# A change to a kernel

A Trainium2 kernel in Tile for eight cores. Each change is traced through the code before it is run; then its result is given, and at the end why.

## The inputs

From the reference program:

~~~python
kernel_name = 'mk_seq_preln_d1_jaxref_r8_403096'
~~~

The reference program's inputs, by name, type and shape, before any split over the cores:

~~~text
L0_attn_inputs: bfloat16 [8, 1024, 128]
L0_attn_ln_gamma: bfloat16 [128]
L0_attn_ln_beta: bfloat16 [128]
L0_attn_Wq: bfloat16 [16, 16]
L0_attn_bq: bfloat16 [16]
L0_attn_Wk: bfloat16 [16, 16]
L0_attn_bk: bfloat16 [16]
L0_attn_Wv: bfloat16 [16, 16]
L0_attn_bv: bfloat16 [16]
L0_attn_Wp: bfloat16 [16, 16]
L0_attn_u_bias: bfloat16 [8, 16]
L0_attn_v_bias: bfloat16 [8, 16]
L0_attn_Wo: bfloat16 [128, 128]
L0_attn_bo: bfloat16 [128]
L0_ffn_Wr1: bfloat16 [128, 64]
L0_ffn_br1: bfloat16 [64]
L0_ffn_ln_scale: bfloat16 [64]
L0_ffn_ln_bias: bfloat16 [64]
L0_ffn_Wr2: bfloat16 [64, 8]
L0_ffn_br2: bfloat16 [8]
L0_ffn_W1: bfloat16 [8, 128, 1024]
L0_ffn_b1: bfloat16 [8, 1024]
L0_ffn_W2: bfloat16 [8, 512, 128]
L0_ffn_b2: bfloat16 [8, 128]
~~~

## The kernel

This version passes the check below. Parts that the changes do not touch are left out, as marked.

~~~python
import math
import numpy as np
import concourse.bass as bass
import concourse.tile as tile
from concourse import mybir
BF = mybir.dt.bfloat16
F32 = mybir.dt.float32
AF = mybir.ActivationFunctionType
OP = mybir.AluOpType
AX = mybir.AxisListType
S, E, H, DH, NT = 1024, 128, 8, 16, 8
NEX, FF = 8, 512
ISC = 1.0 / math.sqrt(128.0)
NPRE = 4
BOUND2 = 64.0 * 75.0 * 75.0
def input_shard_spec():
    return {"L0_attn_inputs": (("core_a", "core_b", "hbm"), None, None)}
def _consts():
    import ml_dtypes
    bf = ml_dtypes.bfloat16
    p = np.arange(128)
    h, c = p // 16, p % 16
# ... lines 23 to 28 left out
        g, hl = divmod(h[i], 4)
# ... lines 30 to 39 left out
    M = (p[:, None] > p[None, :]).astype(float)
# ... lines 41 to 62 left out
    C = np.cos(w[:, None] * n)
    Sn = np.sin(w[:, None] * n)
    PE = np.where((p % 2 == 0)[:, None], Sn, C)[:, :1024]
    trig = np.stack([C[:, 1023::-1], Sn[:, 1023::-1], C[:, 1:1025], Sn[:, 1:1025], PE])
    return small.astype(bf), offs, trig.astype(bf), ident.astype(np.float32)
def kernel(tc, ins, outs):
    nc = tc.nc
    out = outs[0][:, :, :]
    I = {k.replace("L0_attn_", "a_").replace("L0_ffn_", "f_"): v[(slice(None),) * len(v.shape)] for k, v in ins.items()}
    V, A, G, T, SY = nc.vector, nc.scalar, nc.gpsimd, nc.tensor, nc.sync
# ... lines 73 to 75 left out
    id32_d = nc.inline_tensor(id32_np, name="cid32")
    from contextlib import ExitStack
    with ExitStack() as ctx:
        pool = ctx.enter_context(tc.sbuf_pool(name="pers", bufs=1))
        ps = ctx.enter_context(tc.psum_pool(name="ps", bufs=1))
        def sc(shape, dt=F32):
            return ps.tile(shape, dt, name="sc", tag="sc", bufs=2)
        def acc(shape, dt=F32):
            return ps.tile(shape, dt, name="acc", tag="acc", bufs=3)
        def cxt(shape, dt=F32):
            return ps.tile(shape, dt, name="cx", tag="cx", bufs=1)
        def t_(shape, dt, name):
            return pool.tile(shape, dt, name=name, tag=name)
        work = ctx.enter_context(tc.sbuf_pool(name="work", bufs=1))
        eps = t_([128, 4], F32, "eps")
        G.memset(eps[:, 0:1], 1e-10)
# ... lines 92 to 94 left out
        junk = t_([128, 8], F32, "junk")
        A.activation(out=junk[:, 0:1], in_=eps[:, 3:4], func=AF.Sqrt)
        x_sb = t_([128, NT, E], BF, "x_sb")
        xv = I["a_inputs"][0].rearrange("(h p t) e -> h p t e", h=2, p=128)
        for hf in range(2):
# ... lines 100 to 102 left out
        A.dma_start(out=cs[:, 0:256], in_=small_d[:, 0:256])
# ... lines 104 to 112 left out
        trigs = [work.tile([128, 1024], BF, name="trig%d" % i, tag="gg", bufs=4) for i in range(4)] + [t_([128, 1024], BF, "trig4")]
# ... lines 114 to 117 left out
        def con(n):
            o, w = offs[n]
            return cs[:, o:o + w]
        bvb = t_([128, 16], BF, "bvb")
        SY.dma_start(out=bvb[:], in_=I["a_bv"].partition_broadcast(128))
        bob = t_([128, 128], BF, "bob")
# ... lines 124 to 140 left out
        big = pool.tile([128, 16384 if NPRE > 2 else 8192], BF, name="w1r", tag="big", bufs=1)
# ... lines 142 to 150 left out
        def wexp(dst, i):
            G.tensor_tensor(out=dst, in0=bd3, in1=wrep[:, i, :].unsqueeze(1).broadcast_to([128, 8, 16]), op=OP.mult)
# ... lines 153 to 157 left out
        def ln_stats(src, t0, t1, st, mv):
            for t in range(t0, t1):
                V.bn_stats(out=st[:, t, :], in_=src[:, t, :])
            for t in range(t0, t1):
                V.bn_aggr(out=mv[:, t, :], in_=st[:, t, :])
# ... lines 163 to 165 left out
        zq = work.tile([128, 2048], BF, name="zq", tag="gT", bufs=3)
# ... lines 167 to 171 left out
        for hf in range(2):
# ... lines 173 to 188 left out
        A.activation(out=junk[:, 1:2], in_=r0[:, 7:8], func=AF.Exp)
# ... lines 190 to 192 left out
        V.tensor_copy(out=wpT[:], in_=wpT_ps[:])
# ... lines 194 to 196 left out
        tCA = work.tile([128, 1032], BF, name="tCA", tag="pt", bufs=8)
        tSA = work.tile([128, 1032], BF, name="tSA", tag="pt", bufs=8)
        tCB = work.tile([128, 1032], BF, name="tCB", tag="pt", bufs=8)
        tSB = work.tile([128, 1032], BF, name="tSB", tag="pt", bufs=8)
        G.memset(tCB[:, 1024:1032], 0.0)
        G.memset(tSB[:, 1024:1032], 0.0)
        QA = t_([128, 2, 1024], BF, "QA")
        QB = t_([128, 2, 1024], BF, "QB")
        K = t_([128, 2, 1032], BF, "K")
        G.memset(K[:, :, 1024:1032], 0.0)
        pbias = t_([128, 2, 2], F32, "pbias")
        def P(n, g):
            return con(n)[:, 128 * g:128 * g + 128]
        def wg(i, g):
            return wpad[:, i, 4 * g:4 * g + 4].rearrange("p h d -> p (h d)")
        H2 = [slice(0, 512), slice(512, 1024)]
        for sl in H2:
            qp = acc([128, 512])
            T.matmul(qp[:], lhsT=wbd[:, 0].rearrange("p h d -> p (h d)"), rhs=xnT[:, sl], start=True, stop=True)
            A.activation(out=qh[:, sl], in_=qp[:], func=AF.Identity, bias=colf[:, 6:7])
            ap_ = acc([128, 512])
            T.matmul(ap_[:], lhsT=wpT[:], rhs=qh[:, sl], start=True, stop=True)
            A.activation(out=a[:, sl], in_=ap_[:], func=AF.Copy)
            V.tensor_tensor(out=tCA[:, sl], in0=a[:, sl], in1=trigs[0][:, sl], op=OP.mult)
            V.tensor_tensor(out=tSA[:, sl], in0=a[:, sl], in1=trigs[1][:, sl], op=OP.mult)
        pb_ps = acc([128, 2, 2])
        for g in range(2):
            T.matmul(pb_ps[:, g, :], lhsT=P("P0", g), rhs=colb[:], start=(g == 0), stop=True, skip_group_check=True)
        V.tensor_copy(out=pbias[:], in_=pb_ps[:])
        for sl in H2:
            G.tensor_tensor(out=tSB[:, sl], in0=a[:, sl], in1=trigs[3][:, sl], op=OP.mult)
            V.tensor_tensor(out=tCB[:, sl], in0=a[:, sl], in1=trigs[2][:, sl], op=OP.mult)
        def projK(g, hf, eng=None):
            sl = H2[hf]
            kp = acc([128, 512])
            T.matmul(kp[:], lhsT=wg(1, g), rhs=xnT[:, sl], start=True, stop=False)
            T.matmul(kp[:], lhsT=P("P1", g), rhs=trigs[4][:, sl], start=False, stop=True)
            if eng is None:
                V.tensor_scalar(out=K[:, g, sl], in0=kp[:], scalar1=pbias[:, g, 1:2], scalar2=None, op0=OP.add)
            else:
                A.activation(out=K[:, g, sl], in_=kp[:], func=AF.Identity, bias=pbias[:, g, 1:2])
        def projQ(g, A_, hf, eng=None):
            sl = H2[hf]
            qp = acc([128, 512])
            rs = sl if A_ else slice(512 * hf + 1, 512 * hf + 513)
            T.matmul(qp[:], lhsT=wg(0, g), rhs=xnT[:, sl], start=True, stop=False)
            T.matmul(qp[:], lhsT=P("P1", g), rhs=(tCA if A_ else tCB)[:, rs], start=False, stop=False)
            T.matmul(qp[:], lhsT=P("P2" if A_ else "P2n", g), rhs=(tSA if A_ else tSB)[:, rs], start=False, stop=True)
            dst = (QA if A_ else QB)[:, g, sl]
            if eng is None:
                V.tensor_scalar(out=dst, in0=qp[:], scalar1=pbias[:, g, 0:1], scalar2=None, op0=OP.add)
            else:
                A.activation(out=dst, in_=qp[:], func=AF.Identity, bias=pbias[:, g, 0:1])
        for hf in range(2):
            projK(0, hf)
        for hf in range(2):
            projQ(0, False, hf, A)
        for hf in range(2):
            projQ(0, True, hf, A)
        Vt = t_([128, NT, 8, 32], BF, "Vt")
        Vs = t_([128, NT, 8, 16], BF, "Vs")
        G.memset(Vt[:], 0.0)
        G.memset(Vt[:, :, :, 16:17], 1.0)
        wv = wbd[:, 2].rearrange("p h d -> p (h d)")
        bv4 = bvb[:].unsqueeze(1).broadcast_to([128, 32, 16])
        def projV(s):
            for hf in range(2):
                vp = acc([128, 4, 128])
                for t in range(4):
                    if s == 0:
                        cl = xnT[:, 512 * hf + 128 * t:512 * hf + 128 * t + 128]
                    else:
                        cl = xnT[:, 512 * hf + t + 1:512 * hf + t + 510:4]
                    T.matmul(vp[:, t], lhsT=cl, rhs=wv, start=(t == 0), stop=True, skip_group_check=True)
                dst = Vt[:, 4 * hf:4 * hf + 4, :, 0:16] if s == 0 else Vs[:, 4 * hf:4 * hf + 4]
                V.tensor_tensor(out=dst.rearrange("p t h d -> p (t h) d"), in0=vp[:].rearrange("p t (h d) -> p (t h) d", h=8), in1=bv4, op=OP.add)
        projV(0)
        prod = t_([128, 2, 1024], BF, "prod")
        Es = t_([128, NT, 8], F32, "Es")
        xbo = t_([128, NT, 128], F32, "xbo")
        x2 = t_([128, NT, 128], F32, "x2")
        Mi = t_([128, 128], mybir.dt.int16, "Mi")
        V.tensor_copy(out=Mi[:], in_=con("M"))
        Mb = Mi[:].unsqueeze(1).broadcast_to([128, 4, 128])
        def superdiag():
            ep = acc([128, NT, 8])
            for g in range(2):
                V.tensor_tensor(out=prod[:, g], in0=QA[:, g], in1=K[:, g, 1:1025], op=OP.mult)
            for t in range(NT):
                o = 512 * (t // 4) + t % 4
                for g in range(2):
                    T.matmul(ep[:, t, 4 * g:4 * g + 4], lhsT=prod[:, g, o:o + 509:4], rhs=con("selE"), start=(t == 0 and g == 0), stop=True, skip_group_check=True)
            A.activation(out=Es[:], in_=ep[:], func=AF.Exp, scale=ISC)
            V.tensor_tensor(out=Es[:], in0=Es[:], in1=con("emask").rearrange("p (t h) -> p t h", t=NT), op=OP.mult)
            G.tensor_tensor(out=xbo[:], in0=x_sb[:], in1=bob[:].unsqueeze(1).broadcast_to([128, NT, 128]), op=OP.add)
        sqt = {}
        sqs = {}
        nrm = t_([128, 4], F32, "nrm")
        nr1 = t_([1, 4], F32, "nr1")
        flag = t_([1, 1], mybir.dt.int32, "flag")
        def bound_sq(i):
            src = [a[:, 0:1024], QA[:, 0], QA[:, 1], K[:, 0, 0:1024], K[:, 1, 0:1024]][i]
            if i % 2 == 0:
                sqt[i // 2] = work.tile([128, 2048], BF, name="sq", tag="gT", bufs=3)
            sqs[i] = sqt[i // 2][:, 1024 * (i % 2):1024 * (i % 2) + 1024]
            V.tensor_tensor(out=sqs[i], in0=src, in1=src, op=OP.mult)
        def bound_max():
            bp = acc([128, 3, 8, 8])
            for t in range(NT):
                for i in range(5):
                    o = ((i + 1) // 2, 4 * ((i + 1) % 2)) if i else (0, 0)
                    w = 4 if i else 8
                    T.matmul(bp[:, o[0], t, o[1]:o[1] + w], lhsT=sqs[i][:, 128 * t:128 * t + 128], rhs=con("selE") if i else con("sel8"),
                             start=(t == 0 and i == 0), stop=True, skip_group_check=True)
            V.tensor_reduce(out=nrm[:, 0:3], in_=bp[:].rearrange("p i t h -> p i (t h)"), op=OP.max, axis=AX.X)
            np_ = acc([1, 3, 128])
            for i in range(3):
                T.transpose(np_[:, i], nrm[:, i:i + 1], id32[:])
            V.tensor_reduce(out=nr1[:, 0:3], in_=np_[:], op=OP.max, axis=AX.X)
            V.tensor_tensor(out=nr1[:, 1:2], in0=nr1[:, 1:2], in1=nr1[:, 2:3], op=OP.mult)
            V.scalar_tensor_tensor(out=nr1[:, 3:4], in0=nr1[:, 0:1], scalar=8.0, in1=nr1[:, 1:2], op0=OP.mult, op1=OP.add)
            V.tensor_scalar(out=flag[:], in0=nr1[:, 3:4], scalar1=BOUND2, scalar2=None, op0=OP.is_le)
        w1p = t_([128, NEX, 2 * FF], BF, "w1p")
        def prep_w1(e, j):
            wp_ = acc([128, 512])
            T.matmul(wp_[:], lhsT=con("Mp"), rhs=w1[:, e, 512 * j:512 * j + 512], start=True, stop=True)
            V.tensor_copy(out=w1p[:, e, 512 * j:512 * j + 512], in_=wp_[:])
            if j == 1:
                SY.dma_start(out=w1p[0:1, e], in_=I["f_b1"][e:e + 1, :])
        def segs_of(qf, kt):
            d = kt - 4 * qf
            if 0 <= d < 4:
                sg = []
                if d > 0:
                    sg.append((QB, 0, 0, 128 * d))
                if d < 3:
                    sg.append((QA, 128 * d, 128 * (d + 1), 512 - 128 * (d + 1)))
                return sg, 384
            return [(QA if d < 0 else QB, 0, 0, 512)], 512
        pts = {}
        def score_item(qf, g, kt, pr):
            q0 = 512 * qf
            segs, n = segs_of(qf, kt)
            sp = sc([128, 2, 512])
            for si, (Qx, po, qo, w) in enumerate(segs):
                for j in range(2):
                    hl = 2 * pr + j
                    rr = slice(32 * hl, 32 * hl + 32)
                    T.matmul(sp[:, j, po:po + w], lhsT=K[rr, g, 128 * kt:128 * kt + 128], rhs=Qx[rr, g, q0 + qo:q0 + qo + w],
                             start=(si == 0), stop=True, skip_group_check=True)
            pt_ = work.tile([128, 1032], BF, name="pt", tag="pt", bufs=8)
            pt = pt_[:, 0:1024].rearrange("p (j q) -> p j q", j=2)
            A.activation(out=pt[:, :, 0:n], in_=sp[:, :, 0:n], func=AF.Exp, scale=ISC)
            qc = 128 * kt - 1 - q0
            if 0 <= qc < 512:
                V.memset(pt[0:1, :, qc:qc + 1], 0.0)
            pts[qf, g, kt, 2 * pr] = pt[:, 0]
            pts[qf, g, kt, 2 * pr + 1] = pt[:, 1]
        def diag_item(qf, g, hl):
            q0 = 512 * qf
            rr = slice(32 * hl, 32 * hl + 32)
            sb_ = acc([128, 4, 128])
            sa_ = acc([128, 4, 128])
            for tl, Qx in ((sb_, QB), (sa_, QA)):
                for t in range(4):
                    tt = slice(q0 + 128 * t, q0 + 128 * t + 128)
                    T.matmul(tl[:, t], lhsT=K[rr, g, tt], rhs=Qx[rr, g, tt], start=(t == 0), stop=True, skip_group_check=True)
            V.copy_predicated(out=sa_[:], mask=Mb, data=sb_[:])
            pt = work.tile([128, 4, 128], BF, name="ptd", tag="ptd", bufs=8)
            A.activation(out=pt[:], in_=sa_[:], func=AF.Exp, scale=ISC)
            G.affine_select(out=pt[:], in_=pt[:], pattern=[[0, 4], [-1, 128]], compare_op=OP.not_equal, fill=0.0, base=-1, channel_multiplier=1)
            pts[qf, g, "d", hl] = pt[:].rearrange("p t q -> p (t q)")
        cxs = {}
        cTs = {}
        def pv(qf, g, u, first, last):
            if first:
                cxs[qf, g] = cxt([128, 512])
            cx = cxs[qf, g]
            if u == "d":
                sgl = [(4 * qf + t, 128 * t, 128 * t, 128) for t in range(4)]
            else:
                sgl = [(u, po, qo, w) for (_, po, qo, w) in segs_of(qf, u)[0]]
            for si, (kt, po, qo, w) in enumerate(sgl):
                for hl in range(4):
                    T.matmul(cx[32 * hl:32 * hl + 32, qo:qo + w], lhsT=Vt[:, kt, 4 * g + hl, :], rhs=pts[qf, g, u, hl][:, po:po + w],
                             start=(first and si == 0), stop=last, skip_group_check=True)
            if last:
                if g == 0:
                    cTs[qf] = work.tile([128, 2, 512], BF, name="cT", tag="cT", bufs=2)
                V.tensor_copy(out=cTs[qf][:, g], in_=cx[:])
        cnT = [t_([128, 4, 128], BF, "cnT%d" % i) for i in range(2)]
        def post_a(qf):
            cT = cTs[qf]
            ts = slice(4 * qf, 4 * qf + 4)
            ctp = acc([128, 4, 8, 32], BF)
            for t in range(4):
                for g in range(2):
                    T.transpose(ctp[:, t, 4 * g:4 * g + 4].rearrange("p h d -> p (h d)"), cT[:, g, t:t + 509:4], ident)
            den = work.tile([128, 4, 8], F32, name="den", tag="den", bufs=2)
            V.tensor_tensor(out=den[:], in0=ctp[:, :, :, 16], in1=Es[:, ts], op=OP.add)
            V.reciprocal(out=den[:], in_=den[:])
            ev = work.tile([128, 4, 8, 16], F32, name="ev", tag="ev", bufs=2)
            G.tensor_tensor(out=ev[:].rearrange("p t h d -> p (t h) d"), in0=Vs[:, ts].rearrange("p t h d -> p (t h) d"),
                            in1=Es[:, ts].rearrange("p t h -> p (t h)").unsqueeze(2).broadcast_to([128, 32, 16]), op=OP.mult)
            V.tensor_tensor(out=ev[:].rearrange("p t h d -> p (t h) d"), in0=ctp[:, :, :, 0:16].rearrange("p t h d -> p (t h) d"),
                            in1=ev[:].rearrange("p t h d -> p (t h) d"), op=OP.add)
            cn = work.tile([128, 4, 128], BF, name="cn", tag="cn", bufs=2)
            V.tensor_tensor(out=cn[:].rearrange("p t (h d) -> p (t h) d", h=8), in0=ev[:].rearrange("p t h d -> p (t h) d"),
                            in1=den[:].rearrange("p t h -> p (t h)").unsqueeze(2).broadcast_to([128, 32, 16]), op=OP.mult)
            cnp = acc([128, 4, 128], BF)
            for t in range(4):
                T.transpose(cnp[:, t], cn[:, t], ident)
            V.tensor_copy(out=cnT[qf][:], in_=cnp[:])
# ... lines 410 to 412 left out
        V.tensor_copy(out=wr1f[:], in_=wr1[:])
        wr2 = t_([128, 2, 8], F32, "wr2")
        G.memset(wr2[:], 0.0)
        for i in range(2):
            V.tensor_scalar(out=wr2[64 * i:64 * i + 64, i], in0=wr2b[64 * i:64 * i + 64, :], scalar1=0.5, scalar2=None, op0=OP.mult)
        zT1 = [t_([128, 512], BF, "zT1_%d" % i) for i in range(2)]
        wTs = [t_([8, 512], BF, "wTs_%d" % i) for i in range(2)]
        R = {}
        def rt(n, shape, dt=F32):
            return work.tile(shape, dt, name=n, tag=n, bufs=1)
        def rsqrt4(dst, src, e):
            V.tensor_scalar(out=dst, in0=src, scalar1=e, scalar2=None, op0=OP.add)
            G.tensor_tensor(out=dst, in0=dst, in1=mhalf[:, 0:4], op=OP.pow)
        def post_b(hf):
            ts = slice(4 * hf, 4 * hf + 4)
            op_ = acc([128, 4, 128])
            for t in range(4):
                T.matmul(op_[:, t], lhsT=cnT[hf][:, t], rhs=wo[:], start=(t == 0), stop=True, skip_group_check=True)
            V.tensor_tensor(out=x2[:, ts], in0=op_[:], in1=xbo[:, ts], op=OP.add)
        def rbb(i):
            return rb[:, i, :].unsqueeze(1).broadcast_to([128, 4, 64])
        def router(hf):
            st2, mv2, r2 = rt("st2", [128, 4, 6]), rt("mv2", [128, 4, 2]), rt("r2", [128, 4])
            z2 = rt("z2", [128, 4, 128])
            xh = x2[:, 4 * hf:4 * hf + 4]
            ln_stats(xh, 0, 4, st2, mv2)
            rsqrt4(r2[:], mv2[:, :, 1], 1e-5)
            for t in range(4):
                V.tensor_scalar(out=z2[:, t], in0=xh[:, t], scalar1=mv2[:, t, 0:1], scalar2=r2[:, t:t + 1], op0=OP.subtract, op1=OP.mult)
            zp = acc([128, 4, 128])
            for t in range(4):
                T.transpose(zp[:, t], z2[:, t], id32[:])
            zf = rt("zf", [128, 4, 128])
            V.tensor_copy(out=zf[:], in_=zp[:])
            V.tensor_copy(out=zT1[hf][:], in_=zf[:].rearrange("p a b -> p (a b)"))
            G.memset(zT1[hf][0:1, :], 1.0)
            hp = acc([128, 4, 64])
            for t in range(4):
                T.matmul(hp[:, t], lhsT=zf[:, t], rhs=wr1f[:], start=(t == 0), stop=True, skip_group_check=True)
            hs = rt("hs", [128, 4, 64])
            V.tensor_tensor(out=hs[:], in0=hp[:], in1=rbb(0), op=OP.add)
            st3, mv3, r3 = rt("st3", [128, 4, 6]), rt("mv3", [128, 4, 2]), rt("r3", [128, 4])
            ln_stats(hs, 0, 4, st3, mv3)
            rsqrt4(r3[:], mv3[:, :, 1], 1e-6)
            for t in range(4):
                V.tensor_scalar(out=hs[:, t], in0=hs[:, t], scalar1=mv3[:, t, 0:1], scalar2=r3[:, t:t + 1], op0=OP.subtract, op1=OP.mult)
            V.tensor_tensor(out=hs[:], in0=hs[:], in1=rbb(1), op=OP.mult)
            V.tensor_tensor(out=hs[:], in0=hs[:], in1=rbb(2), op=OP.add)
            h3 = rt("h3", [128, 4, 64])
            V.tensor_tensor(out=h3[:], in0=hs[:], in1=hs[:], op=OP.mult)
            V.tensor_scalar(out=h3[:], in0=h3[:], scalar1=0.7978845608028654 * 0.044715, scalar2=0.7978845608028654, op0=OP.mult, op1=OP.add)
            V.tensor_tensor(out=h3[:], in0=h3[:], in1=hs[:], op=OP.mult)
            A.activation(out=h3[:], in_=h3[:], func=AF.Tanh)
            V.scalar_tensor_tensor(out=hs[:], in0=h3[:], scalar=1.0, in1=hs[:], op0=OP.add, op1=OP.mult)
            gp = acc([128, 2, 128])
            for t in range(2):
                T.transpose(gp[:, t], hs[:, 2 * t:2 * t + 2].rearrange("p a b -> p (a b)"), id32[:])
            gTr = rt("gTr", [128, 2, 128])
            V.tensor_copy(out=gTr[:], in_=gp[:])
            lp = acc([128, 4, 8])
            for t in range(2):
                T.matmul(lp[:, 2 * t:2 * t + 2], lhsT=gTr[:, t], rhs=wr2[:], start=(t == 0), stop=True, skip_group_check=True)
            lg, top = rt("lg", [128, 4, 8]), rt("top", [128, 4, 8])
            V.tensor_tensor(out=lg[:], in0=lp[:], in1=br2b[:].unsqueeze(1).broadcast_to([128, 4, 8]), op=OP.add)
            for t in range(4):
                V.max(out=top[:, t], in_=lg[:, t])
            dm = rt("dm", [128, 4, 2])
            V.tensor_tensor(out=dm[:, :, 0], in0=top[:, :, 0], in1=top[:, :, 1], op=OP.subtract)
            A.activation(out=dm[:, :, 0], in_=dm[:, :, 0], func=AF.Tanh, scale=0.5)
            V.tensor_scalar(out=dm[:, :, 1], in0=dm[:, :, 0], scalar1=-0.5, scalar2=0.5, op0=OP.mult, op1=OP.add)
            V.tensor_scalar(out=dm[:, :, 0], in0=dm[:, :, 0], scalar1=0.5, scalar2=0.5, op0=OP.mult, op1=OP.add)
            m1, m2 = rt("m1", [128, 4, 8]), rt("m2", [128, 4, 8])
            for m, k in ((m1, 0), (m2, 1)):
                V.tensor_tensor(out=m[:], in0=lg[:], in1=top[:, :, k:k + 1].broadcast_to([128, 4, 8]), op=OP.is_equal)
                V.tensor_tensor(out=m[:], in0=m[:], in1=dm[:, :, k:k + 1].broadcast_to([128, 4, 8]), op=OP.mult)
            V.tensor_tensor(out=m1[:], in0=m1[:], in1=m2[:], op=OP.add)
            wp_ = acc([8, 4, 128])
            for t in range(4):
                T.transpose(wp_[:, t], m1[:, t], id32[:])
            V.tensor_copy(out=wTs[hf][:], in_=wp_[:].rearrange("p a b -> p (a b)"))
        ze = {}
        def gate(hf, e):
            bp = acc([128, 512])
            T.matmul(bp[:], lhsT=con("oneh")[0:8, 128 * e:128 * e + 128], rhs=wTs[hf][:], start=True, stop=True)
            z = work.tile([128, 512], BF, name="ze", tag="ze", bufs=3)
            V.tensor_tensor(out=z[:], in0=bp[:], in1=zT1[hf][:], op=OP.mult)
            ze[hf, e] = z
        hxt = pool.tile([128, 16384 if NPRE > 2 else 8192], BF, name="hx", tag="big", bufs=1)
        hx = hxt[:, 0:4096 * NPRE].rearrange("p (e j c q) -> p e j c q", e=NPRE, j=2, c=4)
        def pre(e, j, c):
            if j == 0 and c == 0:
                gate(0, e)
            xp = acc([128, 512])
            T.matmul(xp[:], lhsT=w1p[:, e, 512 * j + 128 * c:512 * j + 128 * c + 128], rhs=(zT1[0] if j else ze[0, e])[:], start=True, stop=True)
            V.tensor_copy(out=hx[:, e, j, c], in_=xp[:])
        ys = {}
        def second(hf, e, gT, cs_):
            yp = ys[hf]
            for t in range(4):
                for c in cs_:
                    T.matmul(yp[:, t], lhsT=gT[:, c, 128 * t:128 * t + 128], rhs=w2[:, e, c], start=False, stop=(e == NEX - 1 and c == 3), skip_group_check=True)
        def begin(hf):
            ys[hf] = cxt([128, 4, 128])
            for t in range(4):
                T.matmul(ys[hf][:, t], lhsT=wTs[hf][:, 128 * t:128 * t + 128], rhs=b2s[:], start=(t == 0), stop=False, skip_group_check=True)
        def gtile():
            return work.tile([128, 2048], BF, name="gT", tag="gT", bufs=3)[:].rearrange("p (c q) -> p c q", c=4)
        def expert_pre(e):
            gT = gtile()
            for cc in range(2):
                gg = work.tile([128, 1024], BF, name="gg", tag="gg", bufs=4)[:].rearrange("p (c q) -> p c q", c=2)
                A.activation(out=gg, in_=hx[:, e, 1, 2 * cc:2 * cc + 2], func=AF.Gelu_apprx_tanh)
                V.tensor_tensor(out=gT[:, 2 * cc:2 * cc + 2], in0=gg, in1=hx[:, e, 0, 2 * cc:2 * cc + 2], op=OP.mult)
            second(0, e, gT, range(4))
        def expert(hf, e):
# ... lines 528 to 530 left out
            for cc in range(2):
# ... lines 532 to 535 left out
                gg = work.tile([128, 1024], BF, name="gg", tag="gg", bufs=4)[:].rearrange("p (c q) -> p c q", c=2)
# ... lines 537 to 545 left out
        def finish(hf):
            sl = slice(512 * hf, 512 * hf + 512)
            V.tensor_tensor(out=mine[:, sl].rearrange("p (t e) -> p t e", t=4), in0=ys[hf][:], in1=x2[:, 4 * hf:4 * hf + 4], op=OP.add)
            with tc.collective(replica_groups=[list(range(8))], shared_outs=[every[hf][:]], sems=1) as cc:
                (recv,) = cc.sems
                cc.remote_dma_broadcast_einops(every[hf][:], mine[:, sl], remote_sem=recv, repeat="R p f -> S p R f")
                cc.wait_inc(recv, 16, acquire=[every[hf][:]])
            SY.dma_start(out=out.rearrange("r (h p t) e -> h p r (t e)", h=2, p=128)[hf], in_=every[hf][:])
        units = []
        for qf in range(2):
            for g in range(2):
                kts = [4, 5, 6, 7, 0, 1, 2, 3] if qf == 0 else [0, 1, 2, 3, 4, 5, 6, 7]
                for i, kt in enumerate(kts):
                    units.append((qf, g, kt, i))
        fill = {}
        def at(step, f, *args):
            fill.setdefault(step, []).append((f, args))
        at(2, projV, 1)
        for i, (f, args) in enumerate([(projK, ()), (projQ, (False,)), (projQ, (True,))]):
            for hf in range(2):
                at(i + 1, f, 1, *args, hf)
        for i in range(5):
            at(4 + i, bound_sq, i)
        at(6, superdiag)
        at(9, bound_max)
        for i in range(16):
            at(4 + (i * 12) // 16, prep_w1, i // 2, i % 2)
        S1 = 18
        at(S1, post_a, 0)
        at(S1, post_b, 0)
        at(S1 + 1, router, 0)
        npi = NPRE * 8
        for i in range(npi):
            e, r = divmod(i, 8)
            at(S1 + 3 + (i * 11) // max(npi, 1), pre, e, r // 4, r % 4)
        pend = []
        for n, (qf, g, kt, i) in enumerate(units):
            score_item(qf, g, kt, 0)
            fl = fill.pop(n, [])
            if 2 <= i < 6:
                diag_item(qf, g, i - 2)
            elif fl:
                f, args = fl.pop(0)
                f(*args)
            score_item(qf, g, kt, 1)
            pend.append((qf, g, kt, i == 0, False))
            if i == 6:
                pend.append((qf, g, "d", False, False))
            if i == 7:
                pend[-1] = (qf, g, kt, False, True)
            while len(pend) > 2:
                pv(*pend.pop(0))
            for f, args in fl:
                f(*args)
        while pend:
            pv(*pend.pop(0))
        assert not fill
        post_a(1)
        rv = nc.values_load(flag[0:1, 0:1], min_val=0, max_val=1)
        with tc.If(rv < 1):
            MM = hxt[:, 0:2048].bitcast(mybir.dt.int16)
            DD = hxt[:, 2048:4096].bitcast(mybir.dt.int16)
            G.memset(MM, 1)
            G.memset(DD, 0)
            G.affine_select(out=MM, in_=MM, pattern=[[1, 2048]], compare_op=OP.is_gt, fill=0, base=-1024, channel_multiplier=-1)
            G.affine_select(out=DD, in_=DD, pattern=[[1, 2048]], compare_op=OP.not_equal, fill=1, base=-1025, channel_multiplier=-1)
            cnn = hxt[:, 4096:5120].rearrange("p (t e) -> p t e", t=NT)
            for qt in range(NT):
                qs = slice(128 * qt, 128 * qt + 128)
                ms = slice(1024 - 128 * qt, 2048 - 128 * qt)
                cc8 = work.tile([128, 8], F32, name="cc8", tag="cc8", bufs=2)
# ... lines 617 to 620 left out
                for h in range(H):
# ... lines 622 to 627 left out
                    sS = work.tile([128, 2048], BF, name="sS", tag="gT", bufs=3)[:].bitcast(F32)
# ... lines 629 to 631 left out
                    mx = work.tile([128, 2], F32, name="mx", tag="mx", bufs=2)
# ... lines 633 to 638 left out
                    for kt in range(8):
                        T.transpose(pp[:, kt], pb[:, 128 * kt:128 * kt + 128], ident)
                    pT = hxt[:, 6144:7168].rearrange("p (k q) -> p k q", k=8)
                    V.tensor_copy(out=pT, in_=pp[:])
                    co = acc([128, 16])
                    for kt in range(8):
                        T.matmul(co[:], lhsT=pT[:, kt], rhs=Vt[:, kt, h, 0:16], start=(kt == 0), stop=(kt == 7))
                    V.tensor_scalar(out=cnn[:, qt, 16 * h:16 * h + 16], in0=co[:], scalar1=mx[:, 1:2], scalar2=None, op0=OP.mult)
            for hf in range(2):
                cp2 = acc([128, 512], BF)
                for t in range(4):
                    T.transpose(cp2[:, 128 * t:128 * t + 128], cnn[:, 4 * hf + t], ident)
                V.tensor_copy(out=cnT[hf][:], in_=cp2[:].rearrange("e (p t) -> e t p", t=4))
            post_b(0)
            router(0)
            for e in range(NPRE):
                for r in range(8):
                    pre(e, r // 4, r % 4)
        A.activation(out=junk[0:1, 3:4], in_=cnT[1][0:1, 0, 0:1], func=AF.Gelu_apprx_tanh)
        post_b(1)
        begin(0)
        for e in range(NPRE):
            expert_pre(e)
            if e == 0:
                router(1)
        prev = None
        todo = [(0, e) for e in range(NPRE, NEX)] + [(1, e) for e in range(NEX)]
        if NPRE == 0:
            router(1)
        for hf, e in todo:
            gT = expert(hf, e)
# ... lines 670 to 678 left out
~~~

## The check

Each version is built for the chip and then run in the instruction-level simulator with its race detector on. The run must end, and the outputs must be finite and agree with the reference within bounds. A version can fail by a data race, a semaphore race, a deadlock, NaN or inf, wrong values, a read of memory that it has not written, or a refusal by the build. The simulator fills memory that was never written with NaN and refuses most reads of bytes that still belong to an earlier tile. Tile gives a tile its slot at its first write; tiles of one tag take their slots in the order in which the code first writes them, while other ready work may be reordered; a deadlock over slots is found when the kernel is built.

## Change 1, to the kernel above

~~~diff
--- before.py
+++ after.py
@@ -81,7 +81,9 @@
         def sc(shape, dt=F32):
             return ps.tile(shape, dt, name="sc", tag="sc", bufs=2)
         def acc(shape, dt=F32):
-            return ps.tile(shape, dt, name="acc", tag="acc", bufs=3)
+            return ps.tile(shape, dt, name="acc", tag="acc", bufs=2)
+        def dgt(shape, dt=F32):
+            return ps.tile(shape, dt, name="dg", tag="dg", bufs=1)
         def cxt(shape, dt=F32):
             return ps.tile(shape, dt, name="cx", tag="cx", bufs=1)
         def t_(shape, dt, name):
@@ -224,7 +226,7 @@
             T.matmul(pb_ps[:, g, :], lhsT=P("P0", g), rhs=colb[:], start=(g == 0), stop=True, skip_group_check=True)
         V.tensor_copy(out=pbias[:], in_=pb_ps[:])
         for sl in H2:
-            G.tensor_tensor(out=tSB[:, sl], in0=a[:, sl], in1=trigs[3][:, sl], op=OP.mult)
+            V.tensor_tensor(out=tSB[:, sl], in0=a[:, sl], in1=trigs[3][:, sl], op=OP.mult)
             V.tensor_tensor(out=tCB[:, sl], in0=a[:, sl], in1=trigs[2][:, sl], op=OP.mult)
         def projK(g, hf, eng=None):
             sl = H2[hf]
@@ -259,8 +261,8 @@
         G.memset(Vt[:, :, :, 16:17], 1.0)
         wv = wbd[:, 2].rearrange("p h d -> p (h d)")
         bv4 = bvb[:].unsqueeze(1).broadcast_to([128, 32, 16])
-        def projV(s):
-            for hf in range(2):
+        def projV(s, hfs=(0, 1)):
+            for hf in hfs:
                 vp = acc([128, 4, 128])
                 for t in range(4):
                     if s == 0:
@@ -278,17 +280,20 @@
         Mi = t_([128, 128], mybir.dt.int16, "Mi")
         V.tensor_copy(out=Mi[:], in_=con("M"))
         Mb = Mi[:].unsqueeze(1).broadcast_to([128, 4, 128])
-        def superdiag():
+        sdp = {}
+        G.tensor_tensor(out=xbo[:], in0=x_sb[:], in1=bob[:].unsqueeze(1).broadcast_to([128, NT, 128]), op=OP.add)
+        def sd_prod(g):
+            V.tensor_tensor(out=prod[:, g], in0=QA[:, g], in1=K[:, g, 1:1025], op=OP.mult)
+        def sd_mm():
             ep = acc([128, NT, 8])
-            for g in range(2):
-                V.tensor_tensor(out=prod[:, g], in0=QA[:, g], in1=K[:, g, 1:1025], op=OP.mult)
+            sdp[0] = ep
             for t in range(NT):
                 o = 512 * (t // 4) + t % 4
                 for g in range(2):
                     T.matmul(ep[:, t, 4 * g:4 * g + 4], lhsT=prod[:, g, o:o + 509:4], rhs=con("selE"), start=(t == 0 and g == 0), stop=True, skip_group_check=True)
             A.activation(out=Es[:], in_=ep[:], func=AF.Exp, scale=ISC)
+        def sd_mask():
             V.tensor_tensor(out=Es[:], in0=Es[:], in1=con("emask").rearrange("p (t h) -> p t h", t=NT), op=OP.mult)
-            G.tensor_tensor(out=xbo[:], in0=x_sb[:], in1=bob[:].unsqueeze(1).broadcast_to([128, NT, 128]), op=OP.add)
         sqt = {}
         sqs = {}
         nrm = t_([128, 4], F32, "nrm")
@@ -300,7 +305,8 @@
                 sqt[i // 2] = work.tile([128, 2048], BF, name="sq", tag="gT", bufs=3)
             sqs[i] = sqt[i // 2][:, 1024 * (i % 2):1024 * (i % 2) + 1024]
             V.tensor_tensor(out=sqs[i], in0=src, in1=src, op=OP.mult)
-        def bound_max():
+        bps = {}
+        def bound_mm():
             bp = acc([128, 3, 8, 8])
             for t in range(NT):
                 for i in range(5):
@@ -309,6 +315,7 @@
                     T.matmul(bp[:, o[0], t, o[1]:o[1] + w], lhsT=sqs[i][:, 128 * t:128 * t + 128], rhs=con("selE") if i else con("sel8"),
                              start=(t == 0 and i == 0), stop=True, skip_group_check=True)
             V.tensor_reduce(out=nrm[:, 0:3], in_=bp[:].rearrange("p i t h -> p i (t h)"), op=OP.max, axis=AX.X)
+        def bound_fin():
             np_ = acc([1, 3, 128])
             for i in range(3):
                 T.transpose(np_[:, i], nrm[:, i:i + 1], id32[:])
@@ -349,21 +356,24 @@
             A.activation(out=pt[:, :, 0:n], in_=sp[:, :, 0:n], func=AF.Exp, scale=ISC)
             qc = 128 * kt - 1 - q0
             if 0 <= qc < 512:
-                V.memset(pt[0:1, :, qc:qc + 1], 0.0)
+                G.memset(pt[0:1, :, qc:qc + 1], 0.0)
             pts[qf, g, kt, 2 * pr] = pt[:, 0]
             pts[qf, g, kt, 2 * pr + 1] = pt[:, 1]
-        def diag_item(qf, g, hl):
+        dgs = {}
+        def diag_mm(qf, g, hl):
             q0 = 512 * qf
             rr = slice(32 * hl, 32 * hl + 32)
             sb_ = acc([128, 4, 128])
-            sa_ = acc([128, 4, 128])
+            sa_ = dgt([128, 4, 128])
             for tl, Qx in ((sb_, QB), (sa_, QA)):
                 for t in range(4):
                     tt = slice(q0 + 128 * t, q0 + 128 * t + 128)
                     T.matmul(tl[:, t], lhsT=K[rr, g, tt], rhs=Qx[rr, g, tt], start=(t == 0), stop=True, skip_group_check=True)
             V.copy_predicated(out=sa_[:], mask=Mb, data=sb_[:])
+            dgs[qf, g, hl] = sa_
+        def diag_exp(qf, g, hl):
             pt = work.tile([128, 4, 128], BF, name="ptd", tag="ptd", bufs=8)
-            A.activation(out=pt[:], in_=sa_[:], func=AF.Exp, scale=ISC)
+            A.activation(out=pt[:], in_=dgs[qf, g, hl][:], func=AF.Exp, scale=ISC)
             G.affine_select(out=pt[:], in_=pt[:], pattern=[[0, 4], [-1, 128]], compare_op=OP.not_equal, fill=0.0, base=-1, channel_multiplier=1)
             pts[qf, g, "d", hl] = pt[:].rearrange("p t q -> p (t q)")
         cxs = {}
@@ -386,8 +396,14 @@
                 V.tensor_copy(out=cTs[qf][:, g], in_=cx[:])
         cnT = [t_([128, 4, 128], BF, "cnT%d" % i) for i in range(2)]
         def post_a(qf):
+            for _ in post_ag(qf):
+                pass
+        def post_ag(qf):
             cT = cTs[qf]
             ts = slice(4 * qf, 4 * qf + 4)
+            ev = work.tile([128, 4, 8, 16], F32, name="ev", tag="ev", bufs=2)
+            G.tensor_tensor(out=ev[:].rearrange("p t h d -> p (t h) d"), in0=Vs[:, ts].rearrange("p t h d -> p (t h) d"),
+                            in1=Es[:, ts].rearrange("p t h -> p (t h)").unsqueeze(2).broadcast_to([128, 32, 16]), op=OP.mult)
             ctp = acc([128, 4, 8, 32], BF)
             for t in range(4):
                 for g in range(2):
@@ -395,14 +411,13 @@
             den = work.tile([128, 4, 8], F32, name="den", tag="den", bufs=2)
             V.tensor_tensor(out=den[:], in0=ctp[:, :, :, 16], in1=Es[:, ts], op=OP.add)
             V.reciprocal(out=den[:], in_=den[:])
-            ev = work.tile([128, 4, 8, 16], F32, name="ev", tag="ev", bufs=2)
-            G.tensor_tensor(out=ev[:].rearrange("p t h d -> p (t h) d"), in0=Vs[:, ts].rearrange("p t h d -> p (t h) d"),
-                            in1=Es[:, ts].rearrange("p t h -> p (t h)").unsqueeze(2).broadcast_to([128, 32, 16]), op=OP.mult)
+            yield
             V.tensor_tensor(out=ev[:].rearrange("p t h d -> p (t h) d"), in0=ctp[:, :, :, 0:16].rearrange("p t h d -> p (t h) d"),
                             in1=ev[:].rearrange("p t h d -> p (t h) d"), op=OP.add)
             cn = work.tile([128, 4, 128], BF, name="cn", tag="cn", bufs=2)
             V.tensor_tensor(out=cn[:].rearrange("p t (h d) -> p (t h) d", h=8), in0=ev[:].rearrange("p t h d -> p (t h) d"),
                             in1=den[:].rearrange("p t h -> p (t h)").unsqueeze(2).broadcast_to([128, 32, 16]), op=OP.mult)
+            yield
             cnp = acc([128, 4, 128], BF)
             for t in range(4):
                 T.transpose(cnp[:, t], cn[:, t], ident)
@@ -432,13 +447,18 @@
         def rbb(i):
             return rb[:, i, :].unsqueeze(1).broadcast_to([128, 4, 64])
         def router(hf):
+            for _ in router_g(hf):
+                pass
+        def router_g(hf):
             st2, mv2, r2 = rt("st2", [128, 4, 6]), rt("mv2", [128, 4, 2]), rt("r2", [128, 4])
             z2 = rt("z2", [128, 4, 128])
             xh = x2[:, 4 * hf:4 * hf + 4]
             ln_stats(xh, 0, 4, st2, mv2)
             rsqrt4(r2[:], mv2[:, :, 1], 1e-5)
+            yield
             for t in range(4):
                 V.tensor_scalar(out=z2[:, t], in0=xh[:, t], scalar1=mv2[:, t, 0:1], scalar2=r2[:, t:t + 1], op0=OP.subtract, op1=OP.mult)
+            yield
             zp = acc([128, 4, 128])
             for t in range(4):
                 T.transpose(zp[:, t], z2[:, t], id32[:])
@@ -446,6 +466,7 @@
             V.tensor_copy(out=zf[:], in_=zp[:])
             V.tensor_copy(out=zT1[hf][:], in_=zf[:].rearrange("p a b -> p (a b)"))
             G.memset(zT1[hf][0:1, :], 1.0)
+            yield
             hp = acc([128, 4, 64])
             for t in range(4):
                 T.matmul(hp[:, t], lhsT=zf[:, t], rhs=wr1f[:], start=(t == 0), stop=True, skip_group_check=True)
@@ -454,6 +475,7 @@
             st3, mv3, r3 = rt("st3", [128, 4, 6]), rt("mv3", [128, 4, 2]), rt("r3", [128, 4])
             ln_stats(hs, 0, 4, st3, mv3)
             rsqrt4(r3[:], mv3[:, :, 1], 1e-6)
+            yield
             for t in range(4):
                 V.tensor_scalar(out=hs[:, t], in0=hs[:, t], scalar1=mv3[:, t, 0:1], scalar2=r3[:, t:t + 1], op0=OP.subtract, op1=OP.mult)
             V.tensor_tensor(out=hs[:], in0=hs[:], in1=rbb(1), op=OP.mult)
@@ -462,13 +484,17 @@
             V.tensor_tensor(out=h3[:], in0=hs[:], in1=hs[:], op=OP.mult)
             V.tensor_scalar(out=h3[:], in0=h3[:], scalar1=0.7978845608028654 * 0.044715, scalar2=0.7978845608028654, op0=OP.mult, op1=OP.add)
             V.tensor_tensor(out=h3[:], in0=h3[:], in1=hs[:], op=OP.mult)
+            yield
             A.activation(out=h3[:], in_=h3[:], func=AF.Tanh)
+            yield
             V.scalar_tensor_tensor(out=hs[:], in0=h3[:], scalar=1.0, in1=hs[:], op0=OP.add, op1=OP.mult)
+            yield
             gp = acc([128, 2, 128])
             for t in range(2):
                 T.transpose(gp[:, t], hs[:, 2 * t:2 * t + 2].rearrange("p a b -> p (a b)"), id32[:])
             gTr = rt("gTr", [128, 2, 128])
             V.tensor_copy(out=gTr[:], in_=gp[:])
+            yield
             lp = acc([128, 4, 8])
             for t in range(2):
                 T.matmul(lp[:, 2 * t:2 * t + 2], lhsT=gTr[:, t], rhs=wr2[:], start=(t == 0), stop=True, skip_group_check=True)
@@ -478,7 +504,9 @@
                 V.max(out=top[:, t], in_=lg[:, t])
             dm = rt("dm", [128, 4, 2])
             V.tensor_tensor(out=dm[:, :, 0], in0=top[:, :, 0], in1=top[:, :, 1], op=OP.subtract)
+            yield
             A.activation(out=dm[:, :, 0], in_=dm[:, :, 0], func=AF.Tanh, scale=0.5)
+            yield
             V.tensor_scalar(out=dm[:, :, 1], in0=dm[:, :, 0], scalar1=-0.5, scalar2=0.5, op0=OP.mult, op1=OP.add)
             V.tensor_scalar(out=dm[:, :, 0], in0=dm[:, :, 0], scalar1=0.5, scalar2=0.5, op0=OP.mult, op1=OP.add)
             m1, m2 = rt("m1", [128, 4, 8]), rt("m2", [128, 4, 8])
@@ -486,6 +514,7 @@
                 V.tensor_tensor(out=m[:], in0=lg[:], in1=top[:, :, k:k + 1].broadcast_to([128, 4, 8]), op=OP.is_equal)
                 V.tensor_tensor(out=m[:], in0=m[:], in1=dm[:, :, k:k + 1].broadcast_to([128, 4, 8]), op=OP.mult)
             V.tensor_tensor(out=m1[:], in0=m1[:], in1=m2[:], op=OP.add)
+            yield
             wp_ = acc([8, 4, 128])
             for t in range(4):
                 T.transpose(wp_[:, t], m1[:, t], id32[:])
@@ -500,7 +529,7 @@
         hxt = pool.tile([128, 16384 if NPRE > 2 else 8192], BF, name="hx", tag="big", bufs=1)
         hx = hxt[:, 0:4096 * NPRE].rearrange("p (e j c q) -> p e j c q", e=NPRE, j=2, c=4)
         def pre(e, j, c):
-            if j == 0 and c == 0:
+            if j == 0 and (0, e) not in ze:
                 gate(0, e)
             xp = acc([128, 512])
             T.matmul(xp[:], lhsT=w1p[:, e, 512 * j + 128 * c:512 * j + 128 * c + 128], rhs=(zT1[0] if j else ze[0, e])[:], start=True, stop=True)
@@ -557,49 +586,70 @@
                 kts = [4, 5, 6, 7, 0, 1, 2, 3] if qf == 0 else [0, 1, 2, 3, 4, 5, 6, 7]
                 for i, kt in enumerate(kts):
                     units.append((qf, g, kt, i))
-        fill = {}
-        def at(step, f, *args):
-            fill.setdefault(step, []).append((f, args))
-        at(2, projV, 1)
-        for i, (f, args) in enumerate([(projK, ()), (projQ, (False,)), (projQ, (True,))]):
-            for hf in range(2):
-                at(i + 1, f, 1, *args, hf)
-        for i in range(5):
-            at(4 + i, bound_sq, i)
-        at(6, superdiag)
-        at(9, bound_max)
-        for i in range(16):
-            at(4 + (i * 12) // 16, prep_w1, i // 2, i % 2)
-        S1 = 18
-        at(S1, post_a, 0)
-        at(S1, post_b, 0)
-        at(S1 + 1, router, 0)
-        npi = NPRE * 8
-        for i in range(npi):
-            e, r = divmod(i, 8)
-            at(S1 + 3 + (i * 11) // max(npi, 1), pre, e, r // 4, r % 4)
-        pend = []
-        for n, (qf, g, kt, i) in enumerate(units):
-            score_item(qf, g, kt, 0)
-            fl = fill.pop(n, [])
-            if 2 <= i < 6:
-                diag_item(qf, g, i - 2)
-            elif fl:
-                f, args = fl.pop(0)
-                f(*args)
-            score_item(qf, g, kt, 1)
-            pend.append((qf, g, kt, i == 0, False))
-            if i == 6:
-                pend.append((qf, g, "d", False, False))
-            if i == 7:
-                pend[-1] = (qf, g, kt, False, True)
-            while len(pend) > 2:
+        with tc.manual_schedule():
+            half0 = []
+            for f, args in [(projK, ()), (projQ, (False,)), (projQ, (True,))]:
+                for hf in range(2):
+                    half0.append((f, (1,) + args + (hf,)))
+            w1l = [(prep_w1, (i // 2, i % 2)) for i in range(16)]
+            oth = [(projV, (1, (0,))), (projV, (1, (1,))), (sd_prod, (0,)), (sd_prod, (1,)), (sd_mm, ()), (sd_mask, ())]
+            oth += [(bound_sq, (i,)) for i in range(5)] + [(bound_mm, ()), (bound_fin, ())]
+            while w1l or oth:
+                if w1l:
+                    half0.append(w1l.pop(0))
+                if oth:
+                    half0.append(oth.pop(0))
+            pre_l = [(e, 1, c) for e in range(NPRE) for c in range(4)] + [(e, 0, c) for e in range(NPRE) for c in range(4)]
+            def stage0():
+                yield from post_ag(0)
+                post_b(0)
+                yield
+                yield from router_g(0)
+            chain = None
+            zready = wready = False
+            steps = 0
+            pend = []
+            dlast = None
+            n0 = len(half0)
+            for n, (qf, g, kt, i) in enumerate(units):
+                score_item(qf, g, kt, 0)
+                if dlast is not None:
+                    diag_exp(*dlast)
+                    dlast = None
+                while len(pend) > 2:
+                    pv(*pend.pop(0))
+                if n == 18:
+                    chain = stage0()
+                if chain is not None and next(chain, "end") == "end":
+                    chain = None
+                    wready = True
+                score_item(qf, g, kt, 1)
+                pend.append((qf, g, kt, i == 0, False))
+                if i % 2 == 0:
+                    diag_mm(qf, g, i // 2)
+                    dlast = (qf, g, i // 2)
+                if i == 7:
+                    pend.insert(len(pend) - 1, (qf, g, "d", False, False))
+                    pend[-1] = (qf, g, kt, False, True)
+                if chain is not None:
+                    steps += 1
+                    if next(chain, "end") == "end":
+                        chain = None
+                        wready = True
+                if n < 16:
+                    for _ in range(-(-len(half0) // (16 - n)) if n >= 4 else 2):
+                        if half0:
+                            f, args = half0.pop(0)
+                            f(*args)
+                elif n >= 18 + 4:
+                    for _ in range(-(-len(pre_l) // (32 - n))):
+                        if pre_l and (pre_l[0][1] == 1 or wready):
+                            pre(*pre_l.pop(0))
+            while pend:
                 pv(*pend.pop(0))
-            for f, args in fl:
-                f(*args)
-        while pend:
-            pv(*pend.pop(0))
-        assert not fill
+            for a_ in pre_l:
+                pre(*a_)
+            assert not half0 and chain is None, (len(half0), chain)
         post_a(1)
         rv = nc.values_load(flag[0:1, 0:1], min_val=0, max_val=1)
         with tc.If(rv < 1):
~~~

### Trace

1. The hunks, in order.
   - `acc` goes from 3 bufs to 2, and a new PSUM tag `dg` has 1 buf.
   - The `tSB` product moves from GpSimd to Vector.
   - `projV` takes `hfs`.
   - `superdiag` splits into `sd_prod`, `sd_mm` and `sd_mask`, and the `xbo` sum moves ahead of it.
   - `bound_max` splits into `bound_mm` and `bound_fin`.
   - The `pt` zeroing memset moves from Vector to GpSimd.
   - `diag_item` splits into `diag_mm` (tags `acc`, `dg`) and `diag_exp` (tag `ptd`).
   - `post_a` and `router` become generators, and `ev` is computed earlier.
   - `pre` calls the gate on `(0, e) not in ze` instead of `c == 0`.
   - The unit loop is rewritten under `tc.manual_schedule()`, with lists `half0` and `pre_l` and a generator `chain`.

2. PSUM space. `sc` is [128,2,512] F32, 4 KiB or 2 banks, times 2 bufs: 4 banks. `acc` takes 2, `dg` 1, `cx` 1. The sum is 8 of 8 banks, as before (4+3+1).

3. Engines. `V.tensor_tensor` on `tSB` reads `a` and `trigs[3]`, both SBUF. `G.memset(pt[0:1, ...])` writes SBUF, and GpSimd is barred only from PSUM. The moved `xbo` sum reads `x_sb` and `bob`, both SBUF. `ev` on GpSimd reads `Vs` and `Es`, SBUF. Nothing new puts PSUM on GpSimd.

4. Does any `acc` tile stay open while two others are written? In `diag_mm`, `sb_` is consumed by `V.copy_predicated` inside the function. `ep`, `bp`, `np_`, `zp`, `hp`, `gp`, `lp` and `wp_` are each read before the next `yield` or return. Only `ctp` crosses a yield. At n=18 the first `next(chain)` writes `ctp` and reads it for `den`. Then i=2 is even, so `diag_mm` takes the other slot for `sb_`. The second `next` reads `ctp` into `ev`. No third `acc` tile falls between, because `pre` starts at n=22. Two slots suffice.

5. Does `dg` with one buf stall? `diag_mm` runs at i=0,2,4,6, and `diag_exp(*dlast)` follows at the start of units i=1,3,5,7. The next `dgt` write is one unit later, so the slot is released in code order.

6. Order of `pv`. At i=7 `pend` is [i5, i6] before the append and becomes [i5, i6, "d", i7]. The `diag_exp` for hl=3 ran at the start of that unit, so `pts[..., "d", 3]` exists. For group (0,1), n=15 is i=7: n=16 pops i5 and i6, n=17 pops "d", n=18 pops i7 with `last`. That writes `cTs[0][:, 1]`, and only afterwards comes `if n == 18: chain = stage0()`. The next group's `cxt` tile is written after that copy in the code.

7. Tag `pt`, 8 slots: `tCA`, `tSA`, `tCB`, `tSB` plus two tiles per unit. Units 0 and 1 fill all 8. `half0` gives 2 entries per unit for n<4: n=0 both `projK`, n=1 both `projQ(1, False)`, n=2 both `projQ(1, True)`. So `tCB` and `tSB` are free before unit 2's two tiles, and `tCA` and `tSA` before unit 3's. Unit 0's tiles are freed by the `pv` at n=3, before unit 4. In steady state 3 pending units plus one new tile make 7. At the i=7 turn, [i5, i6, "d", i7] also holds 6 `pt` tiles. It fits.

8. `half0` holds 6+16+13 = 35 entries. Eight go at n<4, leaving 27; n=4 takes ceil(27/12)=3, and n=15 takes all the rest. So `Es`, `Vs` and `w1p` are complete before n=18, and the last read of `w1r` precedes the first write of `hx` in the shared `big` slot.

9. The chain yields 2+1+11 = 14 times, so its 15th `next` ends it, at two per unit from n=18: the first `next` of n=25. `zT1[0]` is written by the 6th `next`, n=20. `pre` with j=1 starts at n=22. The j=0 entries wait for `wready`, and counts 4,4,3,3 leave two j=1 entries at n=26, after `wready`. `wTs[0]` is written before any `gate`.

10. Tag `ze`: `z = work.tile([128, 512], BF, name="ze", tag="ze", bufs=3)`. `pre_l` visits j=0 for e=0,1,2,3. `ze` starts empty, so the gate is called once for each e, giving four tiles `ze[0,0]` to `ze[0,3]` on three slots. In the loop alone, `ze[0,0]` is last read at c=3 of e=0, well before `ze[0,3]` is written. Does anyone read `ze[0,0]` later?

11. Yes: the unchanged `tc.If(rv < 1)` block ends with `router(0)` and `for e in range(NPRE): for r in range(8): pre(e, r // 4, r % 4)`. Formerly r=0 has j=0, c=0 and called `gate(0, e)`, making a new tile. Now `(0, 0) not in ze` is false, as `ze` still holds all four keys, so no gate runs. The matmul for r=0..3 takes `ze[0, 0][:]`, the tile from the loop.

12. Consequence for slots. The accessors of `ze[0,0]` now include matmuls inside the If block, and a tile's release depends on all of its accessors. The same holds for `ze[0,1]` and `ze[0,2]`. All three slots are therefore held until the If block. But `ze[0,3]`, whose first write is the Vector product in `gate(0, 3)` inside the unit loop, needs a slot earlier. Its consumers `pre(3, 0, c)` write `hx`, and the If block's writes to `hxt` come after them in code. So `gate(0, 3)` waits for a release that depends on matmuls inside the If, and the If lies behind the loop that holds `gate(0, 3)`. That is a cycle. It does not depend on whether the branch is taken, because it is built either way.

13. Could the slot be handed on instead, with the later read refused? Then the If's read of `ze[0,0]` would meet `ze[0,3]`'s bytes, a stale-tile read. The release rule in step 12 makes the cycle come first. Even with slots enough, the fallback would use gates from the old `wTs[0]` and `zT1[0]`, but that matters only when the branch runs.

14. Weighing: PSUM, `pt`, `dg`, `acc` and the chain order close. `expert` and `_consts` are left out and do not bear on step 12. The certain fault is four `ze` tiles on three slots, with the first three kept alive by the If block. A deadlock over slots when the kernel is built is forecast.

Verdict before the run: it deadlocks (chance of passing: 5 in 100).

### Result

The version deadlocked.

~~~text
concourse.bass_interp.DeadlockException: Deadlock detected!
Tile ze_1515 (needed by I-1516, InstTensorTensor from kernel.py::527) is waiting for a slot of tag 'ze' (without tag= or offset=, a tile's tag is its name) of pool 'work' (bufs=3); all of that tag's slots are held by ze_1370, ze_1429, ze_1468.
If the tiles on a line above must be live at the same time, raise bufs= for their tag or give some of them another tag.
Core 0, ins I-1518, InstMatmult from kernel.py::535 deadlocked waiting for instruction I-1516, InstTensorTensor from kernel.py::527 to complete in instruction I-1518
Core 0, ins I-1519, InstTensorCopy from kernel.py::536 deadlocked waiting for instruction I-1518, InstMatmult from kernel.py::535 to complete in instruction I-1519
Core 0, ins I-1519, InstTensorCopy from kernel.py::536 deadlocked waiting for instruction I-1516, InstTensorTensor from kernel.py::527 to start in instruction I-1519
Core 0, ins I-1521, InstMatmult from kernel.py::352 deadlocked waiting for instruction I-1518, InstMatmult from kernel.py::535 to start in instruction I-1521
Core 0, ins I-1522, InstMatmult from kernel.py::352 deadlocked waiting for instruction I-1521, InstMatmult from kernel.py::352 to start in instruction I-1522
Core 0, ins I-1524, InstActivation from kernel.py::356 deadlocked waiting for instruction I-1522, InstMatmult from kernel.py::352 to complete in instruction I-1524
Core 0, ins I-1524, InstActivation from kernel.py::356 deadlocked waiting for instruction I-1521, InstMatmult from kernel.py::352 to complete in instruction I-1524
Core 0, ins I-1525, InstMemset from kernel.py::359 deadlocked waiting for instruction I-1524, InstActivation from kernel.py::356 to complete in instruction I-1525
Core 0, ins I-1527, InstActivation from kernel.py::376 deadlocked waiting for instruction I-1524, InstActivation from kernel.py::356 to start in instruction I-1527
Core 0, ins I-1528, InstTensorScalarAffineSelect from kernel.py::377 deadlocked wai
~~~

## Trying a fix

Step 12 found it. `ze_1515`, wanted by I-1516 at line 527, is the product of `gate(0, 3)`. `ze_1370`, `ze_1429` and `ze_1468` are the loop's tiles for e=0, 1, 2, kept by the fallback's `pre`. Renewing the gates there frees them.

~~~diff
--- before.py
+++ after.py
@@ -703,4 +703,5 @@
             router(0)
             for e in range(NPRE):
+                gate(0, e)
                 for r in range(8):
                     pre(e, r // 4, r % 4)
~~~

Each fallback `gate(0, e)` replaces the dictionary entry before `pre` reads it, so the loop's first three tiles end at their own c=3 matmul and `gate(0, 3)` gets a slot. The fallback also uses the new `wTs[0]` and `zT1[0]`. The loop still gates once per expert. The remaining risk is a fault behind this one: two `acc` slots in the left-out lines of `expert` or the fallback, or the fixed order after I-1516. The printed counts close. Chance of passing: 85 in 100.

The patched version passed the check.

The pass confirms that the cause was right and that two `acc` slots suffice, a risk that the forecast had guessed from left-out lines. It does not show whether the fallback's branch was taken, and the patched version was not run on a chip. The patch removes the late readers of the loop's tiles, which is the fault itself, and gives up nothing of the change. Restoring `c == 0` in `pre` would be another place to mend it.

## Why change 1 failed

The deciding rule comes from Tile's release mechanism, and the message bears it out: a slot returns only after every accessor of its tile, and accessors inside an If count whether or not the branch is taken. Before the change, the test `c == 0` made a new gate for each expert inside the If, so no loop tile was read there.

On a chip. The build stops while the instructions are being ordered, so no program exists and nothing reaches a chip.

The trace in hindsight. The forecast was right, and by the real cause. Steps 10 to 12 decided it, and they hold. Recounted and holding too: 8 PSUM banks, 35 `half0` entries, 14 yields, and `pre` counts 4, 4, 3, 3 from n=22.

The result settles step 13's question: the slot is not handed on, so the deadlock comes before any stale read. Step 13's second fault, old gates in the fallback, is absent from the patched version, where `gate(0, e)` runs after `router(0)`; the failing version's branch was never run. Step 14 names the left-out `expert` but rests nothing on it.

To carry over. When a change makes a function reuse a cached tile where it used to create a new one, find every later caller of that function, branches of an If included. Count the cached tiles those callers keep alive, together with any further tile of the tag that must be written before those callers are done, against the tag's `bufs`.
